# A change to a kernel

A Trainium2 kernel in Tile for eight cores. Each change is traced through the code before it is run; then its result is given, and at the end why.

## The inputs

From the reference program:

~~~python
kernel_name = 'mk_sandwich_d1_jaxref_r4_ffcc90'
~~~

The reference program's inputs, by name, type and shape, before any split over the cores:

~~~text
L0_attn_x: bfloat16 [4, 512, 512]
L0_attn_wq: bfloat16 [2048, 512]
L0_attn_wk: bfloat16 [512, 512]
L0_attn_wv: bfloat16 [512, 512]
L0_attn_wo: bfloat16 [512, 2048]
L0_attn_q_norm_w: bfloat16 [2048]
L0_attn_k_norm_w: bfloat16 [512]
L0_ffn_gate_w: bfloat16 [1408, 512]
L0_ffn_up_w: bfloat16 [1408, 512]
L0_ffn_down_w: bfloat16 [512, 1408]
L0_ffn_gate_s: bfloat16 [1408]
L0_ffn_up_s: bfloat16 [1408]
L0_ffn_down_s: bfloat16 [512]
~~~

## The kernel

This version passes the check below.

~~~python
import numpy as np
import concourse.bass as bass
import concourse.tile as tile
from concourse import mybir
from concourse.masks import make_identity
BF = mybir.dt.bfloat16
F32 = mybir.dt.float32
ALU = mybir.AluOpType
ACT = mybir.ActivationFunctionType
GROUPS = [list(range(8))]
JS = ("core_a", "core_b")
ALL = ("core_a", "core_b", "hbm")
NH = 32
def input_shard_spec():
    return {
        "L0_attn_x": (JS, None, None),
        "L0_attn_wq": (JS, "hbm"),
        "L0_attn_wk": (JS, "hbm"),
        "L0_attn_wv": (JS, "hbm"),
        "L0_attn_wo": ("hbm", JS),
        "L0_ffn_gate_w": (ALL, None),
        "L0_ffn_up_w": (ALL, None),
        "L0_ffn_gate_s": (ALL,),
        "L0_ffn_up_s": (ALL,),
        "L0_ffn_down_w": (ALL, None),
        "L0_ffn_down_s": (ALL,),
    }
def kernel(tc, ins, outs):
    nc = tc.nc
    out = outs[0]
    X = ins["L0_attn_x"]
    par = nc.sync.partition_id() % 2
    with (
        tc.sbuf_pool(name="const", bufs=1) as cp,
        tc.sbuf_pool(name="work", bufs=4) as wp,
        tc.psum_pool(name="ps", bufs=4) as pp,
    ):
        def bank(dtype=F32, cols=512, tag="s"):
            return pp.tile([128, cols], dtype, name="ps" + tag, tag=tag, bufs=4 if tag == "s" else 2)
        ident = cp.tile([128, 128], BF, name="ident")
        make_identity(nc, ident[:])
        ones = cp.tile([128, 128], BF, name="ones")
        nc.vector.memset(ones[:], 1.0)
        mhalf = cp.tile([128, 4], F32, name="mhalf")
        nc.vector.memset(mhalf[:], -0.5)
        half = cp.tile([128, 1], BF, name="half")
        nc.vector.memset(half[:], 0.5)
        wk_n = cp.tile([128, 256], BF, name="wk_n")
        nc.scalar.dma_start(out=wk_n[:], in_=ins["L0_attn_wk"][:, :])
        wv_n = cp.tile([128, 256], BF, name="wv_n")
        nc.scalar.dma_start(out=wv_n[:], in_=ins["L0_attn_wv"][:, :])
        wq_n = cp.tile([128, 4, 256], BF, name="wq_n", tag="T0")
        wq_v = ins["L0_attn_wq"].rearrange("(h r d) m -> h d r m", h=2, r=4)
        for h in range(2):
            nc.scalar.dma_start(out=wq_n[64 * h:64 * h + 64], in_=wq_v[h])
        xs = cp.tile([128, 4, 512], BF, name="xs")
        nc.sync.dma_start(
            out=xs[:, 0:3, :],
            in_=X[0, bass.ds((1 - par) * 128, 384), :].rearrange("(t p) d -> p t d", p=128),
        )
        nc.sync.dma_start(out=xs[:, 3, :], in_=X[0, bass.ds(par * 128, 128), :])
        table = nc.inline_tensor(
            np.stack([np.zeros((128, 1)), np.ones((128, 1))]).astype(np.float32), name="parity"
        )
        flag = cp.tile([128, 1], F32, name="flag")
        nc.sync.dma_start(
            out=flag[:], in_=table[bass.ds(par, 1), :, :].rearrange("a p o -> (a p) o")
        )
        wo_n = cp.tile([128, 2, 512], BF, name="wo_n", tag="T1")
        nc.scalar.dma_start(
            out=wo_n[:], in_=ins["L0_attn_wo"].rearrange("(t p) c -> p t c", p=128)
        )
        gun = []
        for nm in ("gate", "up"):
            w = ins[f"L0_ffn_{nm}_w"]
            s = ins[f"L0_ffn_{nm}_s"]
            for lo, n in ((0, 128), (128, 48)):
                t = cp.tile([128, 512], BF, name=f"{nm}n{lo}")
                nc.sync.dma_start(out=t[0:n], in_=w[lo:lo + n, :])
                c = cp.tile([128, 1], BF, name=f"{nm}c{lo}")
                nc.sync.dma_start(out=c[0:n], in_=s[lo:lo + n].rearrange("(p o) -> p o", o=1))
                gun.append((t, c, lo, n))
        dn = cp.tile([64, 1408], BF, name="dn", tag="T2")
        nc.sync.dma_start(out=dn[:], in_=ins["L0_ffn_down_w"][:, :])
        dc = cp.tile([64, 1], BF, name="dc")
        nc.sync.dma_start(out=dc[:], in_=ins["L0_ffn_down_s"].rearrange("(p o) -> p o", o=1))
        qn = cp.tile([32, 2, 64], BF, name="qn")
        kn = cp.tile([8, 2, 64], BF, name="kn")
        for i in range(2):
            nc.scalar.dma_start(
                out=qn[:, i, :], in_=ins["L0_attn_q_norm_w"].rearrange("(h d) -> h d", d=64)
            )
            nc.scalar.dma_start(
                out=kn[:, i, :], in_=ins["L0_attn_k_norm_w"].rearrange("(h d) -> h d", d=64)
            )
        sk = cp.tile([128, 256], BF, name="sk")
        sq = cp.tile([128, 1024], BF, name="sq")
        sv = cp.tile([128, 256], BF, name="sv")
        so = cp.tile([128, 1024], BF, name="so")
        sgu = cp.tile([128, 8, 176], BF, name="sgu")
        sd = cp.tile([128, 704], BF, name="sd")
        gk = cp.tile([128, 8, 256], BF, name="gk")
        gq = cp.tile([128, 8, 1024], BF, name="gq", tag="gq")
        gv = cp.tile([128, 8, 256], BF, name="gv")
        go = cp.tile([128, 8, 1024], BF, name="go")
        ggu = cp.tile([128, 8, 8, 176], BF, name="ggu")
        gd = cp.tile([128, 8, 704], BF, name="gd")
        pt = bank(BF, 1024)
        for k in range(2):
            nc.tensor.transpose(pt[:, 128 * k:128 * k + 128], wk_n[:, 128 * k:128 * k + 128], ident[:])
        nc.vector.tensor_copy(sk[:], pt[:, 0:256])
        pt = bank(BF, 1024)
        for k in range(2):
            for r in range(4):
                o = (4 * k + r) * 128
                nc.tensor.transpose(pt[:, o:o + 128], wq_n[:, r, 128 * k:128 * k + 128], ident[:])
        nc.vector.tensor_copy(sq[:], pt[:])
        pt = bank(BF, 1024)
        for k in range(2):
            nc.tensor.transpose(pt[:, 128 * k:128 * k + 128], wv_n[:, 128 * k:128 * k + 128], ident[:])
        nc.vector.tensor_copy(sv[:], pt[:, 0:256])
        pt = bank(BF, 1024)
        for r in range(4):
            for t in range(2):
                o = (2 * r + t) * 128
                nc.tensor.transpose(pt[:, o:o + 128], wo_n[:, t, 128 * r:128 * r + 128], ident[:])
        nc.vector.tensor_copy(so[:], pt[:])
        for i in range(2):
            pt = bank(BF, 1024)
            for (t, c, lo, n) in gun[2 * i:2 * i + 2]:
                if i == 0:
                    nc.vector.tensor_scalar(t[0:n], t[0:n], c[0:n], None, op0=ALU.mult)
                else:
                    nc.vector.tensor_scalar(t[0:n], t[0:n], c[0:n], half[0:n], op0=ALU.mult, op1=ALU.mult)
                for k in range(4):
                    nc.tensor.transpose(
                        pt[:, k * 176 + lo:k * 176 + lo + n],
                        t[0:n, 128 * k:128 * k + 128],
                        ident[0:n, 0:n],
                    )
            nc.vector.tensor_copy(
                sgu[:, 4 * i:4 * i + 4, :], pt[:, 0:704].rearrange("p (k f) -> p k f", k=4)
            )
        nc.vector.tensor_scalar(dn[:], dn[:], dc[:], None, op0=ALU.mult)
        pt = bank(BF, 1024)
        for m in range(11):
            nc.tensor.transpose(
                pt[:, 64 * m:64 * m + 64], dn[:, 128 * m:128 * m + 128], ident[0:64, 0:64]
            )
        nc.vector.tensor_copy(sd[:], pt[:, 0:704])
        pieces = [(gk, sk), (gq, sq), (gv, sv), (go, so), (ggu, sgu), (gd, sd)]
        with tc.collective(
            replica_groups=GROUPS, shared_outs=[g[:] for g, _ in pieces], sems=len(pieces)
        ) as cc:
            for (g, s), sem in zip(pieces, cc.sems):
                if g is ggu:
                    cc.remote_dma_broadcast_einops(g[:], s[:], remote_sem=sem, repeat="R p k f -> S p k R f")
                else:
                    cc.remote_dma_broadcast_einops(g[:], s[:], remote_sem=sem, repeat="R p f -> S p R f")
            for (g, s), sem in zip(pieces, cc.sems):
                cc.wait_inc(sem, 16, acquire=[g[:]])
        dist = cp.tile([128, 3, 128], F32, name="dist")
        nc.gpsimd.iota(dist[:], [[128, 3], [1, 128]], base=0, channel_multiplier=-1,
                       allow_small_or_imprecise_dtypes=True)
        nc.gpsimd.affine_select(out=dist[:], in_=dist[:], pattern=[[128, 3], [1, 128]], base=0,
                                channel_multiplier=-1, compare_op=ALU.is_ge, fill=1.0e6)
        nc.gpsimd.affine_select(out=dist[:], in_=dist[:], pattern=[[-128, 3], [-1, 128]], base=256,
                                channel_multiplier=1, compare_op=ALU.is_ge, fill=1.0e6)
        dec = cp.tile([128, 4, NH, 128], BF, name="dec", tag="big")
        for h in range(NH):
            nc.scalar.activation(dec[:, 0:3, h, :], dist[:], ACT.Exp, scale=-(2.0 ** (-0.25 * h)))
        nc.vector.tensor_scalar(dec[:, 3], dec[:, 1], flag[:], None, op0=ALU.mult)
        wcol = cp.tile([128, 4, 4], F32, name="wcol")
        pt = bank(BF, 1024)
        nc.tensor.transpose(pt[:, 0:32], qn[:].rearrange("h i d -> h (i d)"), ident[0:32, 0:32])
        nc.tensor.transpose(pt[:, 32:40], kn[:].rearrange("h i d -> h (i d)"), ident[0:8, 0:8])
        knt = cp.tile([128, 8], F32, name="knt")
        nc.vector.tensor_scalar(knt[:], pt[:, 32:40], 0.125, None, op0=ALU.mult)
        for h in range(2):
            sl = slice(64 * h, 64 * h + 64)
            qv = pt[sl, 0:32].rearrange("p (j h r) -> p j h r", j=4, h=2)[:, :, h, :]
            kv = knt[sl].rearrange("p (j h) -> p j h", h=2)[:, :, h:h + 1].to_broadcast([64, 4, 4])
            nc.vector.tensor_tensor(wcol[sl], qv, kv, op=ALU.mult)
        def stats(src, n, nm, eps):
            st = cp.tile([128, n, 6], F32, name=f"st{nm}")
            mv = cp.tile([128, n, 2], F32, name=f"mv{nm}")
            rs = cp.tile([128, n], F32, name=f"rs{nm}")
            for i in range(n):
                nc.vector.bn_stats(st[:, i, :], src[i])
                nc.vector.bn_aggr(mv[:, i, :], st[:, i, :])
            nc.vector.tensor_scalar(rs[:], mv[:, :, 1], eps, None, op0=ALU.add)
            nc.gpsimd.tensor_tensor(rs[:], rs[:], mhalf[:, 0:n], op=ALU.pow)
            return mv, rs
        mv1, rs1 = stats([xs[:, i, :] for i in range(4)], 4, "1", 1e-5)
        hT = cp.tile([128, 4, 512], BF, name="hT")
        for i in range(4):
            hn = wp.tile([128, 512], BF, name="hn", bufs=3)
            nc.vector.tensor_scalar(hn[:], xs[:, i, :], mv1[:, i, 0:1], rs1[:, i:i + 1],
                                    op0=ALU.subtract, op1=ALU.mult)
            pt = bank(BF, 1024)
            for k in range(4):
                nc.tensor.transpose(pt[:, 128 * k:128 * k + 128], hn[:, 128 * k:128 * k + 128], ident[:])
            nc.vector.tensor_copy(
                hT[:, :, 128 * i:128 * i + 128], pt[:, 0:512].rearrange("p (k t) -> p k t", k=4)
            )
        blk = cp.tile([128, 2], BF, name="blk")
        nc.vector.memset(blk[:], 0.0)
        for h in range(2):
            nc.vector.memset(blk[64 * h:64 * h + 64, h:h + 1], 1.0)
        onesf = cp.tile([128, 128], F32, name="onesf")
        nc.vector.memset(onesf[:], 1.0)
        identf = cp.tile([128, 128], F32, name="identf")
        nc.vector.tensor_copy(identf[:], ident[:])
        def rms_spread(sq, ntile, nt, off, n, nm):
            hs = bank(tag="O")
            for t in range(nt):
                for i in range(ntile):
                    c = (t * ntile + i) * 2
                    nc.tensor.matmul(hs[:, c:c + 2], lhsT=sq[:, i, off + 128 * t:off + 128 * t + 128],
                                     rhs=blk[:], start=True, stop=True)
            ss = cp.tile([128, nt], F32, name=f"ss{nm}")
            nc.vector.reduce_sum(
                ss[:], hs[:, 0:nt * ntile * 2].rearrange("p (t c) -> p t c", t=nt),
                axis=mybir.AxisListType.X)
            nc.vector.tensor_scalar(ss[:], ss[:], 1.0 / n, 1e-6, op0=ALU.mult, op1=ALU.add)
            nc.gpsimd.tensor_tensor(ss[:], ss[:], mhalf[:, 0:nt], op=ALU.pow)
            dg = cp.tile([128, nt, 128], F32, name=f"dg{nm}", tag="T0")
            for t in range(nt):
                nc.vector.tensor_scalar(dg[:, t, :], identf[:], ss[:, t:t + 1], None, op0=ALU.mult)
            sp = bank(tag="O")
            nc.tensor.matmul(sp[:, 0:128 * nt], lhsT=onesf[:], rhs=dg[:].rearrange("p t c -> p (t c)"),
                             start=True, stop=True)
            return sp
        kT = cp.tile([128, 4, 512], BF, name="kT")
        ksq = cp.tile([128, 4, 512], BF, name="ksq", tag="C")
        kps = []
        for j in range(4):
            ps = bank()
            for kt in range(4):
                nc.tensor.matmul(
                    ps[:], lhsT=gk[:, 2 * j + kt // 2, 128 * (kt % 2):128 * (kt % 2) + 128],
                    rhs=hT[:, kt, :], start=kt == 0, stop=kt == 3)
            nc.scalar.activation(ksq[:, j, :], ps[:], ACT.Square)
            kps.append(ps)
        sp = rms_spread(ksq, 4, 4, 0, 512.0, "k")
        rkb = cp.tile([128, 512], F32, name="rkb", tag="T1")
        nc.vector.tensor_copy(rkb[:], sp[:])
        for j in range(4):
            nc.vector.tensor_tensor(kT[:, j, :], kps[j][:], rkb[:], op=ALU.mult)
        qw = cp.tile([128, 16, 256], BF, name="qw", tag="B")
        qsq = cp.tile([128, 16, 256], BF, name="qsq", tag="A")
        for p in range(8):
            ps = bank(tag="f")
            for e in range(2):
                j, r = (2 * p + e) // 4, (2 * p + e) % 4
                for kt in range(4):
                    o = ((kt % 2) * 4 + r) * 128
                    nc.tensor.matmul(
                        ps[:, 256 * e:256 * e + 256], lhsT=gq[:, 2 * j + kt // 2, o:o + 128],
                        rhs=hT[:, kt, 256:512], start=kt == 0, stop=kt == 3)
            nc.scalar.activation(
                qsq[:, 2 * p:2 * p + 2, :], ps[:].rearrange("p (e t) -> p e t", e=2), ACT.Square)
            for e in range(2):
                i = 2 * p + e
                nc.vector.tensor_scalar(
                    qw[:, i, :], ps[:, 256 * e:256 * e + 256], wcol[:, i // 4, i % 4:i % 4 + 1], None,
                    op0=ALU.mult)
        sp = rms_spread(qsq, 16, 2, 0, 2048.0, "q")
        rqb = cp.tile([128, 256], BF, name="rqb")
        nc.vector.tensor_copy(rqb[:], sp[:, 0:256])
        qT = cp.tile([128, 16, 256], BF, name="qT")
        for j in range(4):
            nc.vector.tensor_tensor(
                qT[:, 4 * j:4 * j + 4, :], qw[:, 4 * j:4 * j + 4, :],
                rqb[:].unsqueeze(1).to_broadcast([128, 4, 256]), op=ALU.mult)
        V = cp.tile([128, 4, 8, 65], BF, name="V")
        nc.gpsimd.memset(V[:, :, :, 64:65], 1.0)
        gv_v = gv[:].rearrange("p (j x) f -> p j x f", x=2)
        for i in range(4):
            ps = bank(tag="f")
            for kt in range(4):
                nc.tensor.matmul(
                    ps[:], lhsT=hT[:, kt, 128 * i:128 * i + 128],
                    rhs=gv_v[:, :, kt // 2, 128 * (kt % 2):128 * (kt % 2) + 128],
                    start=kt == 0, stop=kt == 3)
            nc.scalar.copy(V[:, i, :, 0:64], ps[:].rearrange("p (g d) -> p g d", g=8))
        UNITS = (((0, 2), (1, 1), (2, 0)), ((3, 0), (0, 3)))
        a_all = cp.tile([128, 2, 2048], BF, name="a", tag="A")
        aT_all = cp.tile([128, 2, 16, 128], BF, name="aT", tag="gq")
        a_t = [a_all[:, qt] for qt in range(2)]
        aT = [aT_all[:, qt] for qt in range(2)]
        def attention(qt):
            for j in range(4):
                probs = [[], []]
                for n, (slot, u) in enumerate(UNITS[qt]):
                    es = []
                    for h in range(2):
                        sl = slice(64 * h, 64 * h + 64)
                        ps = bank()
                        nc.tensor.matmul(
                            ps[:], lhsT=kT[sl, j, 128 * slot:128 * slot + 128],
                            rhs=qT[sl, 4 * j:4 * j + 4, 128 * qt:128 * qt + 128],
                            start=True, stop=True)
                        es.append(ps)
                    for h in range(2):
                        g = 2 * j + h
                        e = wp.tile([128, 512], BF, name="e", bufs=6)
                        nc.scalar.activation(e[:], es[h][:], ACT.Exp)
                        p = wp.tile([128, 512], BF, name="p", bufs=10)
                        eng = nc.gpsimd if (2 * n + h) % 4 == 3 else nc.vector
                        eng.tensor_tensor(
                            p[:], e[:], dec[:, u, 4 * g:4 * g + 4, :].rearrange("p r t -> p (r t)"),
                            op=ALU.mult)
                        probs[h].append((slot, p))
                for h in range(2):
                    g = 2 * j + h
                    O = bank(tag="O")
                    for r in range(4):
                        for n, (slot, p) in enumerate(probs[h]):
                            nc.tensor.matmul(
                                O[:, 65 * r:65 * r + 65], lhsT=p[:, 128 * r:128 * r + 128],
                                rhs=V[:, slot, g, :], start=n == 0, stop=n == len(probs[h]) - 1)
                    Ov = O[:, 0:260].rearrange("p (r c) -> p r c", c=65)
                    rc = wp.tile([128, 4, 1], F32, name="rc", bufs=3)
                    nc.vector.reciprocal(rc[:], Ov[:, :, 64:65])
                    nc.vector.tensor_tensor(
                        a_t[qt][:, 256 * g:256 * g + 256].rearrange("p (r d) -> p r d", r=4),
                        Ov[:, :, 0:64], rc[:].to_broadcast([128, 4, 64]), op=ALU.mult)
                pt = bank(BF, 1024, tag="f")
                for i in range(4):
                    nc.tensor.transpose(pt[:, 128 * i:128 * i + 128],
                                        a_t[qt][:, 512 * j + 128 * i:512 * j + 128 * i + 128], ident[:])
                nc.vector.tensor_copy(aT[qt][:, 4 * j:4 * j + 4, :],
                                      pt[:, 0:512].rearrange("p (i t) -> p i t", i=4))
        go_v = go[:].rearrange("p s (r f) -> p s r f", r=4)
        ggu_v = ggu[:].rearrange("p k s f -> p k (s f)")
        x1 = cp.tile([128, 2, 512], F32, name="x1", tag="C")
        fin = cp.tile([128, 2, 512], BF, name="fin", tag="T2")
        hd = cp.tile([128, 2, 11, 128], BF, name="hd", tag="B")
        def normalize(dst, src, add, nm):
            mv, rs = stats([src], 1, nm, 1e-5)
            if add is None:
                nc.vector.tensor_scalar(dst, src, mv[:, 0, 0:1], rs[:], op0=ALU.subtract, op1=ALU.mult)
            else:
                t = wp.tile([128, 512], F32, name="t", bufs=2)
                nc.vector.tensor_scalar(t[:], src, mv[:, 0, 0:1], rs[:], op0=ALU.subtract, op1=ALU.mult)
                nc.vector.tensor_tensor(dst, t[:], add, op=ALU.add)
        def ffn(qt):
            y = bank(tag="f")
            for i in range(16):
                nc.tensor.matmul(y[:], lhsT=aT[qt][:, i, :],
                                 rhs=go_v[:, 2 * (i // 4):2 * (i // 4) + 2, i % 4, :],
                                 start=i == 0, stop=i == 15)
            normalize(x1[:, qt, :], y[:], xs[:, 2 + qt, :], f"2{qt}")
            hn = wp.tile([128, 512], BF, name="hn", bufs=3)
            normalize(hn[:], x1[:, qt, :], None, f"3{qt}")
            pt = bank(BF, 1024, tag="f")
            for k in range(4):
                nc.tensor.transpose(pt[:, 128 * k:128 * k + 128], hn[:, 128 * k:128 * k + 128], ident[:])
            h2T = wp.tile([128, 4, 128], BF, name="h2T", bufs=2)
            nc.vector.tensor_copy(h2T[:], pt[:, 0:512].rearrange("p (k t) -> p k t", k=4))
            for m0 in range(0, 11, 2):
                n = min(2, 11 - m0)
                ps = bank(tag="f")
                for gu in range(2):
                    for e in range(n):
                        for k in range(4):
                            o = (2 * gu + e) * 128
                            nc.tensor.matmul(
                                ps[:, o:o + 128],
                                lhsT=ggu_v[:, 4 * gu + k, 128 * (m0 + e):128 * (m0 + e) + 128],
                                rhs=h2T[:, k, :], start=k == 0, stop=k == 3)
                th = wp.tile([128, 256], F32, name="th", bufs=3)
                c = 128 * n
                nc.scalar.activation(th[:, 0:c], ps[:, 0:c], ACT.Tanh, scale=0.5)
                nc.vector.scalar_tensor_tensor(th[:, 0:c], th[:, 0:c], 1.0, ps[:, 0:c],
                                               op0=ALU.add, op1=ALU.mult)
                nc.vector.tensor_tensor(
                    hd[:, qt, m0:m0 + n, :].rearrange("p m t -> p (m t)"), th[:, 0:c],
                    ps[:, 256:256 + c], op=ALU.mult)
            y = bank(tag="f")
            for m in range(11):
                nc.tensor.matmul(y[:], lhsT=hd[:, qt, m, :],
                                 rhs=gd[:, :, 64 * m:64 * m + 64], start=m == 0, stop=m == 10)
            normalize(fin[:, qt, :], y[:], x1[:, qt, :], f"4{qt}")
        attention(0)
        attention(1)
        ffn(0)
        ffn(1)
        allo = cp.tile([128, 2, 8, 512], BF, name="allo", tag="big")
        with tc.collective(replica_groups=GROUPS, shared_outs=[allo[:]], sems=2) as cc:
            for qt in range(2):
                cc.remote_dma_broadcast_einops(
                    allo[:, qt], fin[:, qt, :], remote_sem=cc.sems[qt], repeat="R p f -> S p R f")
            for qt in range(2):
                cc.wait_inc(cc.sems[qt], 16, acquire=[allo[:, qt]])
        al_v = allo[:].rearrange("p q (j x) f -> p q j x f", x=2)
        for qt in range(2):
            for x in range(2):
                row = (3 - x) * 128 if qt == 0 else x * 128
                eng = nc.sync if x == 0 else nc.scalar
                eng.dma_start(out=out[:, row:row + 128, :].rearrange("j p f -> p j f"),
                              in_=al_v[:, qt, :, x, :])
~~~

## The check

Each version is built for the chip and then run in the instruction-level simulator with its race detector on. The run must end, and the outputs must be finite and agree with the reference within bounds. A version can fail by a data race, a semaphore race, a deadlock, NaN or inf, wrong values, a read of memory that it has not written, or a refusal by the build. The simulator fills memory that was never written with NaN and refuses most reads of bytes that still belong to an earlier tile. Tile gives a tile its slot at its first write; tiles of one tag take their slots in the order in which the code first writes them, while other ready work may be reordered; a deadlock over slots is found when the kernel is built.

## Change 1, to the kernel above

~~~diff
--- before.py
+++ after.py
@@ -11,6 +11,13 @@
 JS = ("core_a", "core_b")
 ALL = ("core_a", "core_b", "hbm")
 NH = 32
+ND = 4
+NV = NH - ND
+def decay_tables():
+    s = np.arange(128)[:, None, None]
+    off = np.array([0, 128, 256])[None, :, None]
+    slope = (2.0 ** (-0.25 * np.arange(ND, NH)))[None, None, :]
+    return np.exp(slope * (s - off - 64.0)).astype(np.float32)
 def input_shard_spec():
     return {
         "L0_attn_x": (JS, None, None),
@@ -47,18 +54,18 @@
         nc.vector.memset(half[:], 0.5)
         wk_n = cp.tile([128, 256], BF, name="wk_n")
         nc.scalar.dma_start(out=wk_n[:], in_=ins["L0_attn_wk"][:, :])
-        wv_n = cp.tile([128, 256], BF, name="wv_n")
-        nc.scalar.dma_start(out=wv_n[:], in_=ins["L0_attn_wv"][:, :])
-        wq_n = cp.tile([128, 4, 256], BF, name="wq_n", tag="T0")
-        wq_v = ins["L0_attn_wq"].rearrange("(h r d) m -> h d r m", h=2, r=4)
-        for h in range(2):
-            nc.scalar.dma_start(out=wq_n[64 * h:64 * h + 64], in_=wq_v[h])
         xs = cp.tile([128, 4, 512], BF, name="xs")
         nc.sync.dma_start(
             out=xs[:, 0:3, :],
             in_=X[0, bass.ds((1 - par) * 128, 384), :].rearrange("(t p) d -> p t d", p=128),
         )
+        wq_n = cp.tile([128, 4, 256], BF, name="wq_n")
+        wq_v = ins["L0_attn_wq"].rearrange("(h r d) m -> h d r m", h=2, r=4)
+        for h in range(2):
+            nc.scalar.dma_start(out=wq_n[64 * h:64 * h + 64], in_=wq_v[h])
         nc.sync.dma_start(out=xs[:, 3, :], in_=X[0, bass.ds(par * 128, 128), :])
+        wv_n = cp.tile([128, 256], BF, name="wv_n")
+        nc.scalar.dma_start(out=wv_n[:], in_=ins["L0_attn_wv"][:, :])
         table = nc.inline_tensor(
             np.stack([np.zeros((128, 1)), np.ones((128, 1))]).astype(np.float32), name="parity"
         )
@@ -66,24 +73,27 @@
         nc.sync.dma_start(
             out=flag[:], in_=table[bass.ds(par, 1), :, :].rearrange("a p o -> (a p) o")
         )
-        wo_n = cp.tile([128, 2, 512], BF, name="wo_n", tag="T1")
+        ftab = nc.inline_tensor(decay_tables(), name="decays")
+        fac = cp.tile([128, 3, NV], F32, name="fac")
+        nc.sync.dma_start(out=fac[:], in_=ftab[:, :, :])
+        wo_n = cp.tile([128, 2, 512], BF, name="wo_n")
         nc.scalar.dma_start(
             out=wo_n[:], in_=ins["L0_attn_wo"].rearrange("(t p) c -> p t c", p=128)
         )
-        gun = []
+        gun, sbc = [], []
         for nm in ("gate", "up"):
             w = ins[f"L0_ffn_{nm}_w"]
-            s = ins[f"L0_ffn_{nm}_s"]
-            for lo, n in ((0, 128), (128, 48)):
-                t = cp.tile([128, 512], BF, name=f"{nm}n{lo}")
-                nc.sync.dma_start(out=t[0:n], in_=w[lo:lo + n, :])
-                c = cp.tile([128, 1], BF, name=f"{nm}c{lo}")
-                nc.sync.dma_start(out=c[0:n], in_=s[lo:lo + n].rearrange("(p o) -> p o", o=1))
-                gun.append((t, c, lo, n))
-        dn = cp.tile([64, 1408], BF, name="dn", tag="T2")
+            t = cp.tile([128, 2, 512], BF, name=f"{nm}n")
+            nc.sync.dma_start(out=t[:, 0], in_=w[0:128, :])
+            nc.sync.dma_start(out=t[0:48, 1], in_=w[128:176, :])
+            c = cp.tile([128, 176], BF, name=f"{nm}c")
+            nc.sync.dma_start(out=c[:], in_=ins[f"L0_ffn_{nm}_s"].rearrange("(o p) -> o p", o=1).to_broadcast([128, 176]))
+            gun.append(t)
+            sbc.append(c)
+        dn = cp.tile([64, 1408], BF, name="dn")
         nc.sync.dma_start(out=dn[:], in_=ins["L0_ffn_down_w"][:, :])
-        dc = cp.tile([64, 1], BF, name="dc")
-        nc.sync.dma_start(out=dc[:], in_=ins["L0_ffn_down_s"].rearrange("(p o) -> p o", o=1))
+        dc = cp.tile([128, 64], BF, name="dc")
+        nc.sync.dma_start(out=dc[:], in_=ins["L0_ffn_down_s"].rearrange("(o p) -> o p", o=1).to_broadcast([128, 64]))
         qn = cp.tile([32, 2, 64], BF, name="qn")
         kn = cp.tile([8, 2, 64], BF, name="kn")
         for i in range(2):
@@ -99,9 +109,9 @@
         so = cp.tile([128, 1024], BF, name="so")
         sgu = cp.tile([128, 8, 176], BF, name="sgu")
         sd = cp.tile([128, 704], BF, name="sd")
-        gk = cp.tile([128, 8, 256], BF, name="gk")
+        gk = cp.tile([128, 8, 256], BF, name="gk", tag="gk")
         gq = cp.tile([128, 8, 1024], BF, name="gq", tag="gq")
-        gv = cp.tile([128, 8, 256], BF, name="gv")
+        gv = cp.tile([128, 8, 256], BF, name="gv", tag="gv")
         go = cp.tile([128, 8, 1024], BF, name="go")
         ggu = cp.tile([128, 8, 8, 176], BF, name="ggu")
         gd = cp.tile([128, 8, 704], BF, name="gd")
@@ -114,40 +124,39 @@
             for r in range(4):
                 o = (4 * k + r) * 128
                 nc.tensor.transpose(pt[:, o:o + 128], wq_n[:, r, 128 * k:128 * k + 128], ident[:])
-        nc.vector.tensor_copy(sq[:], pt[:])
+        nc.vector.tensor_copy(sq[:, 0:512], pt[:, 0:512])
+        nc.scalar.copy(sq[:, 512:1024], pt[:, 512:1024])
         pt = bank(BF, 1024)
         for k in range(2):
             nc.tensor.transpose(pt[:, 128 * k:128 * k + 128], wv_n[:, 128 * k:128 * k + 128], ident[:])
-        nc.vector.tensor_copy(sv[:], pt[:, 0:256])
+        nc.scalar.copy(sv[:], pt[:, 0:256])
         pt = bank(BF, 1024)
         for r in range(4):
             for t in range(2):
                 o = (2 * r + t) * 128
                 nc.tensor.transpose(pt[:, o:o + 128], wo_n[:, t, 128 * r:128 * r + 128], ident[:])
-        nc.vector.tensor_copy(so[:], pt[:])
+        nc.scalar.copy(so[:], pt[:])
         for i in range(2):
             pt = bank(BF, 1024)
-            for (t, c, lo, n) in gun[2 * i:2 * i + 2]:
-                if i == 0:
-                    nc.vector.tensor_scalar(t[0:n], t[0:n], c[0:n], None, op0=ALU.mult)
-                else:
-                    nc.vector.tensor_scalar(t[0:n], t[0:n], c[0:n], half[0:n], op0=ALU.mult, op1=ALU.mult)
+            for lo, n in ((0, 128), (128, 48)):
                 for k in range(4):
                     nc.tensor.transpose(
                         pt[:, k * 176 + lo:k * 176 + lo + n],
-                        t[0:n, 128 * k:128 * k + 128],
-                        ident[0:n, 0:n],
-                    )
-            nc.vector.tensor_copy(
-                sgu[:, 4 * i:4 * i + 4, :], pt[:, 0:704].rearrange("p (k f) -> p k f", k=4)
-            )
-        nc.vector.tensor_scalar(dn[:], dn[:], dc[:], None, op0=ALU.mult)
+                        gun[i][0:n, lo // 128, 128 * k:128 * k + 128], ident[0:n, 0:n])
+            pv = pt[:, 0:704].rearrange("p (k f) -> p k f", k=4)
+            sb = sbc[i][:].unsqueeze(1).to_broadcast([128, 4, 176])
+            if i == 0:
+                nc.vector.tensor_tensor(sgu[:, 0:4, :], pv, sb, op=ALU.mult)
+            else:
+                nc.vector.scalar_tensor_tensor(sgu[:, 4:8, :], pv, 0.5, sb, op0=ALU.mult, op1=ALU.mult)
         pt = bank(BF, 1024)
         for m in range(11):
             nc.tensor.transpose(
                 pt[:, 64 * m:64 * m + 64], dn[:, 128 * m:128 * m + 128], ident[0:64, 0:64]
             )
-        nc.vector.tensor_copy(sd[:], pt[:, 0:704])
+        nc.vector.tensor_tensor(
+            sd[:].rearrange("p (m f) -> p m f", m=11), pt[:, 0:704].rearrange("p (m f) -> p m f", m=11),
+            dc[:].unsqueeze(1).to_broadcast([128, 11, 64]), op=ALU.mult)
         pieces = [(gk, sk), (gq, sq), (gv, sv), (go, so), (ggu, sgu), (gd, sd)]
         with tc.collective(
             replica_groups=GROUPS, shared_outs=[g[:] for g, _ in pieces], sems=len(pieces)
@@ -166,10 +175,14 @@
                                 channel_multiplier=-1, compare_op=ALU.is_ge, fill=1.0e6)
         nc.gpsimd.affine_select(out=dist[:], in_=dist[:], pattern=[[-128, 3], [-1, 128]], base=256,
                                 channel_multiplier=1, compare_op=ALU.is_ge, fill=1.0e6)
-        dec = cp.tile([128, 4, NH, 128], BF, name="dec", tag="big")
-        for h in range(NH):
+        dec = cp.tile([128, 4, ND, 128], BF, name="dec")
+        for h in range(ND):
             nc.scalar.activation(dec[:, 0:3, h, :], dist[:], ACT.Exp, scale=-(2.0 ** (-0.25 * h)))
+        frep = cp.tile([128, 4, NV, 65], BF, name="frep", tag="frep")
+        for u in range(3):
+            nc.scalar.copy(frep[:, u], fac[:, u, :].unsqueeze(2).to_broadcast([128, NV, 65]))
         nc.vector.tensor_scalar(dec[:, 3], dec[:, 1], flag[:], None, op0=ALU.mult)
+        nc.vector.tensor_scalar(frep[:, 3], frep[:, 1], flag[:], None, op0=ALU.mult)
         wcol = cp.tile([128, 4, 4], F32, name="wcol")
         pt = bank(BF, 1024)
         nc.tensor.transpose(pt[:, 0:32], qn[:].rearrange("h i d -> h (i d)"), ident[0:32, 0:32])
@@ -191,49 +204,36 @@
             nc.vector.tensor_scalar(rs[:], mv[:, :, 1], eps, None, op0=ALU.add)
             nc.gpsimd.tensor_tensor(rs[:], rs[:], mhalf[:, 0:n], op=ALU.pow)
             return mv, rs
-        mv1, rs1 = stats([xs[:, i, :] for i in range(4)], 4, "1", 1e-5)
+        st1 = cp.tile([128, 4, 6], F32, name="st1")
+        mv1 = cp.tile([128, 4, 2], F32, name="mv1")
+        nm1 = cp.tile([128, 4], F32, name="nm1")
         hT = cp.tile([128, 4, 512], BF, name="hT")
         for i in range(4):
+            nc.vector.bn_stats(st1[:, i, :], xs[:, i, :])
+            nc.vector.bn_aggr(mv1[:, i, :], st1[:, i, :])
             hn = wp.tile([128, 512], BF, name="hn", bufs=3)
-            nc.vector.tensor_scalar(hn[:], xs[:, i, :], mv1[:, i, 0:1], rs1[:, i:i + 1],
-                                    op0=ALU.subtract, op1=ALU.mult)
+            if i < 3:
+                nc.vector.tensor_scalar(nm1[:, i:i + 1], mv1[:, i, 0:1], -1.0, None, op0=ALU.mult)
+                nc.scalar.activation(hn[:], xs[:, i, :], ACT.Identity, bias=nm1[:, i:i + 1])
+            else:
+                nc.vector.tensor_scalar(hn[:], xs[:, i, :], mv1[:, i, 0:1], None, op0=ALU.subtract)
             pt = bank(BF, 1024)
             for k in range(4):
                 nc.tensor.transpose(pt[:, 128 * k:128 * k + 128], hn[:, 128 * k:128 * k + 128], ident[:])
             nc.vector.tensor_copy(
                 hT[:, :, 128 * i:128 * i + 128], pt[:, 0:512].rearrange("p (k t) -> p k t", k=4)
             )
+        rs1 = cp.tile([128, 4], F32, name="rs1")
+        ev1 = cp.tile([128, 4], F32, name="ev1")
+        nc.vector.tensor_scalar(rs1[:], mv1[:, :, 1], 1e-5, None, op0=ALU.add)
+        nc.vector.tensor_scalar(ev1[:], rs1[:], 1e-6, None, op0=ALU.mult)
+        nc.gpsimd.tensor_tensor(rs1[:], rs1[:], mhalf[:], op=ALU.pow)
         blk = cp.tile([128, 2], BF, name="blk")
         nc.vector.memset(blk[:], 0.0)
         for h in range(2):
             nc.vector.memset(blk[64 * h:64 * h + 64, h:h + 1], 1.0)
-        onesf = cp.tile([128, 128], F32, name="onesf")
-        nc.vector.memset(onesf[:], 1.0)
-        identf = cp.tile([128, 128], F32, name="identf")
-        nc.vector.tensor_copy(identf[:], ident[:])
-        def rms_spread(sq, ntile, nt, off, n, nm):
-            hs = bank(tag="O")
-            for t in range(nt):
-                for i in range(ntile):
-                    c = (t * ntile + i) * 2
-                    nc.tensor.matmul(hs[:, c:c + 2], lhsT=sq[:, i, off + 128 * t:off + 128 * t + 128],
-                                     rhs=blk[:], start=True, stop=True)
-            ss = cp.tile([128, nt], F32, name=f"ss{nm}")
-            nc.vector.reduce_sum(
-                ss[:], hs[:, 0:nt * ntile * 2].rearrange("p (t c) -> p t c", t=nt),
-                axis=mybir.AxisListType.X)
-            nc.vector.tensor_scalar(ss[:], ss[:], 1.0 / n, 1e-6, op0=ALU.mult, op1=ALU.add)
-            nc.gpsimd.tensor_tensor(ss[:], ss[:], mhalf[:, 0:nt], op=ALU.pow)
-            dg = cp.tile([128, nt, 128], F32, name=f"dg{nm}", tag="T0")
-            for t in range(nt):
-                nc.vector.tensor_scalar(dg[:, t, :], identf[:], ss[:, t:t + 1], None, op0=ALU.mult)
-            sp = bank(tag="O")
-            nc.tensor.matmul(sp[:, 0:128 * nt], lhsT=onesf[:], rhs=dg[:].rearrange("p t c -> p (t c)"),
-                             start=True, stop=True)
-            return sp
         kT = cp.tile([128, 4, 512], BF, name="kT")
         ksq = cp.tile([128, 4, 512], BF, name="ksq", tag="C")
-        kps = []
         for j in range(4):
             ps = bank()
             for kt in range(4):
@@ -241,55 +241,84 @@
                     ps[:], lhsT=gk[:, 2 * j + kt // 2, 128 * (kt % 2):128 * (kt % 2) + 128],
                     rhs=hT[:, kt, :], start=kt == 0, stop=kt == 3)
             nc.scalar.activation(ksq[:, j, :], ps[:], ACT.Square)
-            kps.append(ps)
-        sp = rms_spread(ksq, 4, 4, 0, 512.0, "k")
-        rkb = cp.tile([128, 512], F32, name="rkb", tag="T1")
-        nc.vector.tensor_copy(rkb[:], sp[:])
-        for j in range(4):
-            nc.vector.tensor_tensor(kT[:, j, :], kps[j][:], rkb[:], op=ALU.mult)
-        qw = cp.tile([128, 16, 256], BF, name="qw", tag="B")
-        qsq = cp.tile([128, 16, 256], BF, name="qsq", tag="A")
-        for p in range(8):
-            ps = bank(tag="f")
-            for e in range(2):
-                j, r = (2 * p + e) // 4, (2 * p + e) % 4
-                for kt in range(4):
-                    o = ((kt % 2) * 4 + r) * 128
-                    nc.tensor.matmul(
-                        ps[:, 256 * e:256 * e + 256], lhsT=gq[:, 2 * j + kt // 2, o:o + 128],
-                        rhs=hT[:, kt, 256:512], start=kt == 0, stop=kt == 3)
-            nc.scalar.activation(
-                qsq[:, 2 * p:2 * p + 2, :], ps[:].rearrange("p (e t) -> p e t", e=2), ACT.Square)
-            for e in range(2):
-                i = 2 * p + e
-                nc.vector.tensor_scalar(
-                    qw[:, i, :], ps[:, 256 * e:256 * e + 256], wcol[:, i // 4, i % 4:i % 4 + 1], None,
-                    op0=ALU.mult)
-        sp = rms_spread(qsq, 16, 2, 0, 2048.0, "q")
-        rqb = cp.tile([128, 256], BF, name="rqb")
-        nc.vector.tensor_copy(rqb[:], sp[:, 0:256])
-        qT = cp.tile([128, 16, 256], BF, name="qT")
-        for j in range(4):
-            nc.vector.tensor_tensor(
-                qT[:, 4 * j:4 * j + 4, :], qw[:, 4 * j:4 * j + 4, :],
-                rqb[:].unsqueeze(1).to_broadcast([128, 4, 256]), op=ALU.mult)
-        V = cp.tile([128, 4, 8, 65], BF, name="V")
-        nc.gpsimd.memset(V[:, :, :, 64:65], 1.0)
+            nc.vector.tensor_copy(kT[:, j, :], ps[:])
+        hk = bank(tag="O")
+        for t in range(4):
+            for j in range(4):
+                c = (t * 4 + j) * 2
+                nc.tensor.matmul(hk[:, c:c + 2], lhsT=ksq[:, j, 128 * t:128 * t + 128],
+                                 rhs=blk[:], start=True, stop=True)
+        rk = cp.tile([128, 4], F32, name="rk")
+        nc.vector.reduce_sum(rk[:], hk[:, 0:32].rearrange("p (t c) -> p t c", t=4),
+                             axis=mybir.AxisListType.X)
+        nc.vector.scalar_tensor_tensor(rk[:], rk[:], 1.0 / 512, ev1[:], op0=ALU.mult, op1=ALU.add)
+        nc.gpsimd.tensor_tensor(rk[:], rk[:], mhalf[:], op=ALU.pow)
+        qT = [[None] * 4 for _ in range(2)]
+        def make_q(qt):
+            qsq = cp.tile([128, 4, 512], BF, name=f"qsq{qt}", tag="A")
+            qw = cp.tile([128, 4, 512], BF, name=f"qw{qt}", tag="B")
+            hs = bank(tag="O")
+            for j in range(4):
+                ps = bank(tag="f")
+                for r in range(4):
+                    for kt in range(4):
+                        o = ((kt % 2) * 4 + r) * 128
+                        nc.tensor.matmul(
+                            ps[:, 128 * r:128 * r + 128], lhsT=gq[:, 2 * j + kt // 2, o:o + 128],
+                            rhs=hT[:, kt, 256 + 128 * qt:384 + 128 * qt], start=kt == 0, stop=kt == 3)
+                nc.scalar.activation(qsq[:, j, :], ps[:], ACT.Square)
+                nc.vector.tensor_tensor(
+                    qw[:, j, :].rearrange("p (r t) -> p r t", r=4), ps[:].rearrange("p (r t) -> p r t", r=4),
+                    wcol[:, j, :].unsqueeze(2).to_broadcast([128, 4, 128]), op=ALU.mult)
+                for r in range(4):
+                    c = (4 * j + r) * 2
+                    nc.tensor.matmul(hs[:, c:c + 2], lhsT=qsq[:, j, 128 * r:128 * r + 128],
+                                     rhs=blk[:], start=True, stop=True)
+            rq = cp.tile([128, 1], F32, name=f"rq{qt}")
+            nc.vector.reduce_sum(rq[:], hs[:, 0:32], axis=mybir.AxisListType.X)
+            nc.vector.scalar_tensor_tensor(rq[:], rq[:], 1.0 / 2048, ev1[:, 2 + qt:3 + qt],
+                                           op0=ALU.mult, op1=ALU.add)
+            nc.gpsimd.tensor_tensor(rq[:], rq[:], mhalf[:, 0:1], op=ALU.pow)
+            dg = cp.tile([128, 128], BF, name=f"dg{qt}")
+            nc.vector.tensor_scalar(dg[:], ident[:], rq[:], None, op0=ALU.mult)
+            sp = bank(tag="O")
+            nc.tensor.matmul(sp[:, 0:128], lhsT=ones[:], rhs=dg[:], start=True, stop=True)
+            rqb = cp.tile([128, 128], BF, name=f"rqb{qt}")
+            nc.vector.tensor_copy(rqb[:], sp[:, 0:128])
+            for j in range(4):
+                t = cp.tile([128, 512], BF, name=f"qT{qt}{j}")
+                nc.vector.tensor_tensor(
+                    t[:].rearrange("p (r t) -> p r t", r=4),
+                    qw[:, j, :].rearrange("p (r t) -> p r t", r=4),
+                    rqb[:].unsqueeze(1).to_broadcast([128, 4, 128]), op=ALU.mult)
+                qT[qt][j] = t
+        V = [cp.tile([128, 8, 65], BF, name=f"V{i}") for i in range(4)]
+        for i in range(4):
+            nc.gpsimd.memset(V[i][:, :, 64:65], 1.0)
         gv_v = gv[:].rearrange("p (j x) f -> p j x f", x=2)
-        for i in range(4):
+        def make_v(i):
             ps = bank(tag="f")
             for kt in range(4):
                 nc.tensor.matmul(
                     ps[:], lhsT=hT[:, kt, 128 * i:128 * i + 128],
                     rhs=gv_v[:, :, kt // 2, 128 * (kt % 2):128 * (kt % 2) + 128],
                     start=kt == 0, stop=kt == 3)
-            nc.scalar.copy(V[:, i, :, 0:64], ps[:].rearrange("p (g d) -> p g d", g=8))
+            nc.scalar.activation(V[i][:, :, 0:64], ps[:].rearrange("p (g d) -> p g d", g=8),
+                                 ACT.Copy, scale=rs1[:, i:i + 1])
+        def scale_v(slot, u):
+            t = cp.tile([128, NV, 65], BF, name=f"vd{slot}{u}")
+            n = NV // 4
+            nc.vector.tensor_tensor(
+                t[:].rearrange("p (g r) d -> p g r d", r=4),
+                V[slot][:, ND // 4:8, :].unsqueeze(2).to_broadcast([128, n, 4, 65]),
+                frep[:, u].rearrange("p (g r) d -> p g r d", r=4), op=ALU.mult)
+            return t
         UNITS = (((0, 2), (1, 1), (2, 0)), ((3, 0), (0, 3)))
-        a_all = cp.tile([128, 2, 2048], BF, name="a", tag="A")
-        aT_all = cp.tile([128, 2, 16, 128], BF, name="aT", tag="gq")
-        a_t = [a_all[:, qt] for qt in range(2)]
+        aT_all = cp.tile([128, 2, 16, 128], BF, name="aT")
+        a_t = [cp.tile([128, 2048], BF, name=f"a{qt}", tag=("gk", "gv")[qt]) for qt in range(2)]
         aT = [aT_all[:, qt] for qt in range(2)]
         def attention(qt):
+            vd = [scale_v(slot, u) for slot, u in UNITS[qt]]
             for j in range(4):
                 probs = [[], []]
                 for n, (slot, u) in enumerate(UNITS[qt]):
@@ -299,27 +328,33 @@
                         ps = bank()
                         nc.tensor.matmul(
                             ps[:], lhsT=kT[sl, j, 128 * slot:128 * slot + 128],
-                            rhs=qT[sl, 4 * j:4 * j + 4, 128 * qt:128 * qt + 128],
-                            start=True, stop=True)
+                            rhs=qT[qt][j][sl, :], start=True, stop=True)
                         es.append(ps)
                     for h in range(2):
                         g = 2 * j + h
-                        e = wp.tile([128, 512], BF, name="e", bufs=6)
-                        nc.scalar.activation(e[:], es[h][:], ACT.Exp)
-                        p = wp.tile([128, 512], BF, name="p", bufs=10)
-                        eng = nc.gpsimd if (2 * n + h) % 4 == 3 else nc.vector
-                        eng.tensor_tensor(
-                            p[:], e[:], dec[:, u, 4 * g:4 * g + 4, :].rearrange("p r t -> p (r t)"),
-                            op=ALU.mult)
-                        probs[h].append((slot, p))
+                        p = wp.tile([128, 512], BF, name="p", bufs=12)
+                        nc.scalar.activation(p[:], es[h][:], ACT.Exp, scale=rk[:, slot:slot + 1])
+                        if 4 * g < ND:
+                            nc.vector.tensor_tensor(
+                                p[:], p[:], dec[:, u, 4 * g:4 * g + 4, :].rearrange("p r t -> p (r t)"),
+                                op=ALU.mult)
+                        elif u in (0, 2):
+                            sgn = 1 if u == 0 else -1
+                            pv = p[:].rearrange("p (r t) -> p r t", r=4)
+                            nc.gpsimd.affine_select(
+                                out=pv, in_=pv, pattern=[[0, 4], [sgn, 128]], base=0,
+                                channel_multiplier=-sgn, compare_op=ALU.is_ge, fill=0.0)
+                        probs[h].append(p)
                 for h in range(2):
                     g = 2 * j + h
                     O = bank(tag="O")
                     for r in range(4):
-                        for n, (slot, p) in enumerate(probs[h]):
+                        for n, (slot, u) in enumerate(UNITS[qt]):
+                            head = 4 * g + r
+                            rhs = V[slot][:, g, :] if head < ND else vd[n][:, head - ND, :]
                             nc.tensor.matmul(
-                                O[:, 65 * r:65 * r + 65], lhsT=p[:, 128 * r:128 * r + 128],
-                                rhs=V[:, slot, g, :], start=n == 0, stop=n == len(probs[h]) - 1)
+                                O[:, 65 * r:65 * r + 65], lhsT=probs[h][n][:, 128 * r:128 * r + 128],
+                                rhs=rhs, start=n == 0, stop=n == len(UNITS[qt]) - 1)
                     Ov = O[:, 0:260].rearrange("p (r c) -> p r c", c=65)
                     rc = wp.tile([128, 4, 1], F32, name="rc", bufs=3)
                     nc.vector.reciprocal(rc[:], Ov[:, :, 64:65])
@@ -336,29 +371,40 @@
         ggu_v = ggu[:].rearrange("p k s f -> p k (s f)")
         x1 = cp.tile([128, 2, 512], F32, name="x1", tag="C")
         fin = cp.tile([128, 2, 512], BF, name="fin", tag="T2")
-        hd = cp.tile([128, 2, 11, 128], BF, name="hd", tag="B")
-        def normalize(dst, src, add, nm):
-            mv, rs = stats([src], 1, nm, 1e-5)
-            if add is None:
-                nc.vector.tensor_scalar(dst, src, mv[:, 0, 0:1], rs[:], op0=ALU.subtract, op1=ALU.mult)
-            else:
-                t = wp.tile([128, 512], F32, name="t", bufs=2)
-                nc.vector.tensor_scalar(t[:], src, mv[:, 0, 0:1], rs[:], op0=ALU.subtract, op1=ALU.mult)
-                nc.vector.tensor_tensor(dst, t[:], add, op=ALU.add)
-        def ffn(qt):
+        hd = cp.tile([128, 2, 11, 128], BF, name="hd", tag="frep")
+        def mean_rstd(src, nm):
+            st = cp.tile([128, 6], F32, name=f"st{nm}")
+            mv = cp.tile([128, 2], F32, name=f"mv{nm}")
+            rs = cp.tile([128, 1], F32, name=f"rs{nm}")
+            nc.vector.bn_stats(st[:], src)
+            nc.vector.bn_aggr(mv[:], st[:])
+            nc.vector.tensor_scalar(rs[:], mv[:, 1:2], 1e-5, None, op0=ALU.add)
+            nc.gpsimd.tensor_tensor(rs[:], rs[:], mhalf[:, 0:1], op=ALU.pow)
+            return mv[:, 0:1], rs[:]
+        def add_norm(dst, src, add, nm):
+            m, rs = mean_rstd(src, nm)
+            t = wp.tile([128, 512], F32, name="t", bufs=2)
+            nc.vector.tensor_scalar(t[:], src, m, None, op0=ALU.subtract)
+            nc.vector.scalar_tensor_tensor(dst, t[:], rs, add, op0=ALU.mult, op1=ALU.add)
+        h2T = [cp.tile([128, 4, 128], BF, name=f"h2T{qt}") for qt in range(2)]
+        def proj(qt):
             y = bank(tag="f")
             for i in range(16):
                 nc.tensor.matmul(y[:], lhsT=aT[qt][:, i, :],
                                  rhs=go_v[:, 2 * (i // 4):2 * (i // 4) + 2, i % 4, :],
                                  start=i == 0, stop=i == 15)
-            normalize(x1[:, qt, :], y[:], xs[:, 2 + qt, :], f"2{qt}")
+            add_norm(x1[:, qt, :], y[:], xs[:, 2 + qt, :], f"2{qt}")
+            m, rs = mean_rstd(x1[:, qt, :], f"3{qt}")
             hn = wp.tile([128, 512], BF, name="hn", bufs=3)
-            normalize(hn[:], x1[:, qt, :], None, f"3{qt}")
-            pt = bank(BF, 1024, tag="f")
+            nc.vector.tensor_scalar(hn[:], x1[:, qt, :], m, None, op0=ALU.subtract)
+            dg = cp.tile([128, 128], BF, name=f"dh{qt}")
+            nc.vector.tensor_scalar(dg[:], ident[:], rs, None, op0=ALU.mult)
+            pt = bank(tag="f")
             for k in range(4):
-                nc.tensor.transpose(pt[:, 128 * k:128 * k + 128], hn[:, 128 * k:128 * k + 128], ident[:])
-            h2T = wp.tile([128, 4, 128], BF, name="h2T", bufs=2)
-            nc.vector.tensor_copy(h2T[:], pt[:, 0:512].rearrange("p (k t) -> p k t", k=4))
+                nc.tensor.matmul(pt[:, 128 * k:128 * k + 128], lhsT=hn[:, 128 * k:128 * k + 128],
+                                 rhs=dg[:], start=True, stop=True)
+            nc.vector.tensor_copy(h2T[qt][:], pt[:].rearrange("p (k t) -> p k t", k=4))
+        def ffn(qt):
             for m0 in range(0, 11, 2):
                 n = min(2, 11 - m0)
                 ps = bank(tag="f")
@@ -369,7 +415,7 @@
                             nc.tensor.matmul(
                                 ps[:, o:o + 128],
                                 lhsT=ggu_v[:, 4 * gu + k, 128 * (m0 + e):128 * (m0 + e) + 128],
-                                rhs=h2T[:, k, :], start=k == 0, stop=k == 3)
+                                rhs=h2T[qt][:, k, :], start=k == 0, stop=k == 3)
                 th = wp.tile([128, 256], F32, name="th", bufs=3)
                 c = 128 * n
                 nc.scalar.activation(th[:, 0:c], ps[:, 0:c], ACT.Tanh, scale=0.5)
@@ -382,12 +428,19 @@
             for m in range(11):
                 nc.tensor.matmul(y[:], lhsT=hd[:, qt, m, :],
                                  rhs=gd[:, :, 64 * m:64 * m + 64], start=m == 0, stop=m == 10)
-            normalize(fin[:, qt, :], y[:], x1[:, qt, :], f"4{qt}")
+            add_norm(fin[:, qt, :], y[:], x1[:, qt, :], f"4{qt}")
+        make_q(0)
+        for i in range(3):
+            make_v(i)
         attention(0)
+        make_q(1)
+        make_v(3)
         attention(1)
+        proj(0)
+        proj(1)
         ffn(0)
         ffn(1)
-        allo = cp.tile([128, 2, 8, 512], BF, name="allo", tag="big")
+        allo = cp.tile([128, 2, 8, 512], BF, name="allo", tag="gq")
         with tc.collective(replica_groups=GROUPS, shared_outs=[allo[:]], sems=2) as cc:
             for qt in range(2):
                 cc.remote_dma_broadcast_einops(
~~~

### Trace

1. The diff, in order.
 - Header: `ND=4`, `NV=28`, `decay_tables()` giving [128,3,28].
 - Loads: reordered. `wq_n`, `wo_n`, `dn` lose tags T0, T1, T2. `fac` is loaded. Gate/up weights go into [128,2,512] tiles, scales into broadcast rows.
 - Tags: `gk`, `gv` named.
 - Scales: applied while PSUM is evacuated. Some copies move to ScalarE.
 - Decay: `dec` shrinks to 4 heads; `frep` [128,4,28,65] added.
 - Norm 1: only subtracts the mean; `rs1`, `ev1` come later.
 - K: unnormalised `kT`, per-token `rk`.
 - Q/V: `make_q` (tags A, B, O, f), `make_v`, `scale_v`.
 - Attention: `scale=rk`, masks by `affine_select`, `vd` as rhs, `a0`/`a1` in tags gk/gv.
 - Tail: `hd` in tag frep, `add_norm`, `proj`, `allo` in tag gq.

2. Weight loads. `t[:, 0]` holds rows 0..127 and `t[0:48, 1]` rows 128..175. The transposes read `gun[i][0:n, lo // 128, ...]`: lo=0 takes 128 rows from slice 0, lo=128 takes 48 from slice 1. Rows 48..127 of slice 1 are never read. Column `k*176+f` of `pt` meets `sbc[f]`, the scale of row f; up also gets 0.5. For down, `64*m+f` meets `dc[f]`. All 704 columns are written first. Each instruction has one PSUM input and one SBUF input, and legal SBUF outputs.

3. The sq copies: VectorE reads `pt[:, 0:512]` and ScalarE the other half of one bank. Do they collide? The Trainium skill's PSUM page makes two engines reading one bank an error, but Tile serializes same-bank accesses by two engines within a tensor. Closed.

4. Norm algebra. With h'=x−mean, k=rs·k'. Then k/sqrt(mean k²+1e-6) equals k'/sqrt(mean k'²+1e-6/rs²), and 1/rs²=var+1e-5. `ev1 = rs1*1e-6` is taken while `rs1` still holds var+1e-5; the in-place pow follows as a tracked WAR. The `rk` sum covers 4 j × 2 columns, so 512 features; `rq` covers 16×2=32 columns, 2048 features. `ev1[:, 2+qt]` matches token tiles 2 and 3, as `hT` 256+128qt does. Correct.

5. Orientation. A score tile has keys on partitions, so `scale=rk[:, slot:slot+1]` is per key. V rows are tokens, so `scale=rs1[:, i:i+1]` fits, and column 64 stays 1. `ACT.Copy` with a pointer scale: the skill's ScalarE page gives scale as an immediate or a [128,1] pointer for an ACTIVATE. The back end's special Copy operand handling is not described further, which leaves a small doubt. `sp = ones.T @ dg` puts rq[t] in column t on every partition; `qw` is [d,r,t]. Right.

6. Decay factor. Wanted: exp(−slope·(off+t−s)). The table holds exp(slope·(s−off−64)); the missing exp(−slope·(t−64)) depends only on the query and cancels between columns 0..63 and 64. `frep` covers column 64 too, so numerator and denominator share it. Range at the steepest head, 4, slope 0.5: largest exp(31.5)≈5e13. For t=0, u=0 only s=0 survives with exp(−32)≈1e-14; its reciprocal is finite. u=2 underflows to 0, where true weights are at most exp(−64.5) at distance 129 or more. Head 31, slope about 0.0046, is near 1. No inf, no empty denominator.

7. Masks. u=0: keep t−s≥0. u=2: distance 256+t−s≤256 means s−t≥0, which sgn=−1 gives. u=1: distance 1..255, no mask. u=3: `frep[:, 3]` is `frep[:,1]*flag`, zero on even cores, for values and ones column alike; slot 3 with u=0 keeps the sum positive. Group g=0 is exactly heads 0..3 and uses `dec`; for g=1 head−ND runs 0..3, for g=7 24..27. Bounds hold.

8. `scale_v`: `V[slot][:, 1:8, :]` broadcast to [128,7,4,65], matching (g r)=28. This needs three free dimensions; the vector page describes the tensor-tensor layout as three 3-D patterns, with partitions carried apart. Output collapses. `make_v(0..2)` precede attention(0), whose slots are 0,1,2; attention(1) needs 3 and 0, with `make_v(3)` before it. Every V byte is written.

9. Slots. gk's readers are the K matmuls, ahead of `a0`. gv's last reader is `make_v(3)`, ahead of `a1`'s first write in attention(1). gq's last reader is `make_q(1)`; `allo` (16384 bytes, same as gq) comes much later. frep's last read is `scale_v(0,3)`, before `hd`. A, B: qsq1/qw1 follow qsq0/qw0's reads in `make_q(0)`. C: ksq ends with hk. Is there a cycle in PSUM? hs holds one O slot while f slots pass; those need ScalarE/VectorE work ready from earlier tiles; sp takes the other O slot. No holder needs a later tile of its own tag.

10. Remote writes into `allo` reuse gq's bytes. `shared_outs=[allo[:]]` names it to the collective, and `fin` depends on all of this core's attention; the handshake with peers is the collective's, whose internals are not printed.

11. Space, bytes per partition, 32-byte rounding.
 - Constants and weight inputs through kn: 18336.
 - Send buffers: 9344.
 - Gather buffers: 74752.
 - dist 1536, dec 4096, frep 14560: 20192.
 - hT, kT, A, B, C: 20480.
 - dg and rqb 1024, qT 8192, V 4224, vd 5×3648=18240, aT 8192, fin 2048, h2T 2048, dh 512: 44480.
 - Small tiles: about 1120.
 - Work: hn 3072, p 12288, rc 96, t 4096, th 3072: 22624.
 Sum 211328 against 224−16 KiB = 212992. It fits by 1664. This takes differently named tiles as separate and assumes no further hidden carveout. PSUM is 4+2+2=8 banks.

12. Matmul groups. In `hk` and `hs` each two-column product is start and stop alone; later starts clear bits, not data. In `make_q` the four r groups run one after another. The reduces read only columns 0:32, all written. The two score matmuls at rows 0 and 64 go to different banks.

13. `proj`: hn.T @ diag(rs) gives hn[t,d]·rs[t]. The bf16 rounding of rs is about 0.4% at most, alike in kind to `rqb`. `add_norm` computes (src−m)·rs+add, as before. `p` is changed in place by VectorE or GpSimd on SBUF, tracked by Tile ahead of the matmul.

14. Weighing. No certain fault appears. The riskiest places are the 1664-byte margin and the reuse of gq for `allo`, closed by `make_q(1)` standing before the collective with `tag="gq"`. The factored decay is exact up to rounding. The forecast is that it passes, with a build refusal as the leading alternative.

Verdict before the run: it passes the check (chance of passing: 82 in 100).

### Result

The version passed the check.

## Why change 1 passed

A near version was refused by the build:

~~~text
ValueError: Not enough space for pool "work" with 22.09375 kb per partition, max_allocated=0 in MemoryType.SB. There was 10.0625 kb per partition left
Pool allocated at kernel.py:51
~~~

From that version to this one:

~~~diff
--- before.py
+++ after.py
@@ -110,7 +110,7 @@
         sgu = cp.tile([128, 8, 176], BF, name="sgu")
         sd = cp.tile([128, 704], BF, name="sd")
-        gk = cp.tile([128, 8, 256], BF, name="gk")
+        gk = cp.tile([128, 8, 256], BF, name="gk", tag="gk")
         gq = cp.tile([128, 8, 1024], BF, name="gq", tag="gq")
-        gv = cp.tile([128, 8, 256], BF, name="gv")
+        gv = cp.tile([128, 8, 256], BF, name="gv", tag="gv")
         go = cp.tile([128, 8, 1024], BF, name="go")
         ggu = cp.tile([128, 8, 8, 176], BF, name="ggu")
@@ -179,5 +179,5 @@
         for h in range(ND):
             nc.scalar.activation(dec[:, 0:3, h, :], dist[:], ACT.Exp, scale=-(2.0 ** (-0.25 * h)))
-        frep = cp.tile([128, 4, NV, 65], BF, name="frep")
+        frep = cp.tile([128, 4, NV, 65], BF, name="frep", tag="frep")
         for u in range(3):
             nc.scalar.copy(frep[:, u], fac[:, u, :].unsqueeze(2).to_broadcast([128, NV, 65]))
@@ -315,7 +315,6 @@
             return t
         UNITS = (((0, 2), (1, 1), (2, 0)), ((3, 0), (0, 3)))
-        a_all = cp.tile([128, 2, 2048], BF, name="a")
         aT_all = cp.tile([128, 2, 16, 128], BF, name="aT")
-        a_t = [a_all[:, qt] for qt in range(2)]
+        a_t = [cp.tile([128, 2048], BF, name=f"a{qt}", tag=("gk", "gv")[qt]) for qt in range(2)]
         aT = [aT_all[:, qt] for qt in range(2)]
         def attention(qt):
@@ -373,5 +372,5 @@
         x1 = cp.tile([128, 2, 512], F32, name="x1", tag="C")
         fin = cp.tile([128, 2, 512], BF, name="fin", tag="T2")
-        hd = cp.tile([128, 2, 11, 128], BF, name="hd")
+        hd = cp.tile([128, 2, 11, 128], BF, name="hd", tag="frep")
         def mean_rstd(src, nm):
             st = cp.tile([128, 6], F32, name=f"st{nm}")
~~~

It holds by space in SBUF, the closest place. The near version kept `a_all` (8192 bytes per partition) and `hd` (5632) in slots of their own. The message says pool "work" needs 22.09375 kb (22624 bytes) while 10.0625 kb (10304) were left: 12320 short. Putting `a0` and `a1` under tags "gk" and "gv" and `hd` under "frep" frees 13824, so this version fits with 1504 bytes to spare. The deciding rule, that a pool must fit in what is left, is the message's; that tiles of one tag share slots is Tile's.

Each sharing is also sound in order. `gk` is last read by the K matmuls, before `a0` is written. `gv` is last read by `make_v(3)`, which stands before `attention(1)` writes `a1`. `frep` is last read by `scale_v` for slot 0, u=3, at the head of `attention(1)`, before `ffn(0)` writes `hd`. Slots equal or exceed the newcomers: 4096, 4096 and 14560 bytes against 4096, 4096 and 5632.

The decay factors hold because the dropped factor depends on the query alone and `frep` also scales column 64, so `reciprocal` cancels it.

The trace in hindsight. Steps 9 and 11 decided it: slot order and the byte sum. Step 11's entries are exact if `mhalf`, `half` and `flag` (96 bytes together) are counted with the small tiles: 18336 and 1120; counted with the constants, the two are 18432 and 1024. Either way the total 211328 stands, as does work at 22624, which the message confirms. "It fits by 1664" is 1504 by the message; the 160 bytes between have no printed source. Step 13's "about 0.4% at most" is right: bf16 keeps eight significant bits, so rounding to nearest errs by at most 2^-8. Step 8's "with partitions carried apart" is borne out by the Trainium skill's SBUF page, where one count of active channels stands beside the element patterns. Step 10 rested on the collective's unprinted handshake. The pass settles for the build and simulator the space, the `ACT.Copy` pointer scale, the broadcast operand and the gq reuse; the chip is not run.

To carry over. When a change to a nearly full SBUF adds buffers and gives old tags to new tiles, add up the pools in bytes and check that each shared slot's last read precedes the newcomer's first write.
